# A change to a kernel

A Trainium2 kernel in Tile for eight cores. Each change is traced through the code before it is run; then its result is given, and at the end why.

## The inputs

From the reference program:

~~~python
kernel_name = 'mk_metaformer_d1_conv_nchw128_r2_b13d08'
~~~

The reference program's inputs, by name, type and shape, before any split over the cores:

~~~text
x: bfloat16 [4, 64, 128, 128]
L0_conv_Wq: bfloat16 [64, 64]
L0_conv_bq: bfloat16 [64]
L0_conv_Wkv: bfloat16 [64, 128]
L0_conv_bkv: bfloat16 [128]
L0_conv_rel_bias: bfloat16 [225, 4]
L0_conv_Wproj: bfloat16 [64, 64]
L0_conv_bproj: bfloat16 [64]
L0_ffn_router_w: bfloat16 [64, 8]
L0_ffn_router_b: bfloat16 [8]
L0_ffn_expert_w: bfloat16 [8, 64, 64]
L0_ffn_expert_b: bfloat16 [8, 64]
~~~

## The kernel

This version passes the check below.

~~~python
import numpy as np
import concourse.bass as bass
import concourse.tile as tile
from concourse import mybir
from concourse.libnrt import PhysicalAddress, get_dma_mask_from_physical
DT = mybir.dt
BF, F32 = DT.bfloat16, DT.float32
ALU = mybir.AluOpType
ACTF = mybir.ActivationFunctionType
AX = mybir.AxisListType
ENG = mybir.EngineType
def input_shard_spec():
    return {"x": (("core_a", "core_b"), None, None, None)}
def _core(arm, rank):
    base = int(arm) % 128
    base -= base % 8
    for pnc in range(8):
        pa = PhysicalAddress.from_phys(base + pnc, node_id=arm.node_id_4)
        if pa.to_logical() % 8 == rank:
            return base + pnc, pa
    raise AssertionError
def _count(src, dst):
    return bin(get_dma_mask_from_physical(src, dst)).count("1")
def kernel(tc, ins, outs):
    nc = tc.nc
    T, V, S, G, Y = nc.tensor, nc.vector, nc.scalar, nc.gpsimd, nc.sync
    out = outs[0]
    x = ins["x"][0]
    Wq, Wkv, bq, bkv = ins["L0_conv_Wq"], ins["L0_conv_Wkv"], ins["L0_conv_bq"], ins["L0_conv_bkv"]
    relb, Wp, bp = ins["L0_conv_rel_bias"], ins["L0_conv_Wproj"], ins["L0_conv_bproj"]
    rw, rb, ew, eb = (ins["L0_ffn_router_w"], ins["L0_ffn_router_b"],
                      ins["L0_ffn_expert_w"], ins["L0_ffn_expert_b"])
    PIECES = [[(0, 1)], [(0, 1)], [(0, 1)], [(0,), (1,)]]
    recv = [[nc.dram_tensor(f"recv{k}_{j}", [3, 64, len(gs), 16, 128], BF) for j, gs in enumerate(PIECES[k])]
            for k in range(2)]
    gdram = [nc.dram_tensor(f"gd{k}", [16, 1024], BF) for k in range(2)]
    allrecv = [r for p in recv for r in p]
    nq = sum(map(len, PIECES))
    from contextlib import ExitStack, nullcontext
    es = ExitStack()
    with es:
        cst = es.enter_context(tc.sbuf_pool(name="cst", bufs=1))
        big = es.enter_context(tc.sbuf_pool(name="big", bufs=1))
        wk = es.enter_context(tc.sbuf_pool(name="wk", bufs=2))
        pS = es.enter_context(tc.psum_pool(name="pS", bufs=2))
        pX = es.enter_context(tc.psum_pool(name="pX", bufs=1))
        pR = es.enter_context(tc.psum_pool(name="pR", bufs=1))
        pB = es.enter_context(tc.psum_pool(name="pB", bufs=2))
        pF = es.enter_context(tc.psum_pool(name="pF", bufs=2))
        oms = [big.tile([128, 2, 512], BF, name=f"om{k}") for k in range(4)]
        rcs = [big.tile([128, 3, 2, 1024], BF, name=f"rc{k}") for k in (2, 3)]
        cc = es.enter_context(tc.collective(replica_groups=[list(range(8))],
                                            shared_outs=[r[:] for r in allrecv] + [t[:] for t in oms + rcs], sems=2 * nq))
        S.preload_act_table_set("natural_log_exp_and_others")
        zz = cst.tile([128, 512], BF, name="zz")
        V.memset(zz[:], 0.0)
        def warm(n, ins=None):
            wt = pX.tile([128, 512], F32, name="wt", tag="X")
            with (tc.issue_after(ins) if ins is not None else nullcontext()):
              for _ in range(n):
                T.matmul(wt[:], zz[:, 0:128], zz[:], start=True, stop=True, skip_group_check=True)
        warm(10)
        def ctile(shape, dt, name):
            return cst.tile(shape, dt, name=name)
        pid = Y.partition_id()
        hf = pid % 2
        xt = big.tile([128, 32, 128], BF, name="xt")
        xv = x.rearrange("c (a h) w -> a c h w", a=2)
        for q in range(4):
            Y.dma_start(out=xt[:, q * 8:q * 8 + 8, :].rearrange("p h w -> p (h w)"),
                        in_=xv[:, :, bass.ds(hf * 32 + q * 8, 8), :].rearrange("a c h w -> a c (h w)"))
        Wall = ctile([64, 268], BF, "Wall")
        R15 = ctile([8, 15, 8, 4], BF, "R15")
        We2 = ctile([128, 8, 64], BF, "We2")
        bsel = ctile([16, 2, 64], BF, "bsel")
        rbb = ctile([128, 8], BF, "rbb")
        S.dma_start(out=Wall[:, 0:64], in_=Wq[:, :])
        S.dma_start(out=Wall[:, 64:192], in_=Wkv[:, :])
        S.dma_start(out=Wall[:, 192:193], in_=bq[:].unsqueeze(1))
        S.dma_start(out=R15[:].rearrange("p y x h -> p y (x h)"),
                    in_=bass.AP(relb, 0, [[4, 8], [60, 15], [1, 32]]))
        xr = big.tile([128, 4, 2, 8, 64], BF, name="xr")
        def load_xr(k):
            for s in range(2):
                for g in range(2):
                    r0 = 64 * g + 16 * k + 8 * s
                    Y.dma_start(out=xr[s * 64:s * 64 + 64, k, g],
                                in_=x[:, r0:r0 + 8, bass.ds(hf * 64, 64)])
        load_xr(0)
        idf = ctile([128, 128], F32, "idf")
        G.memset(idf[:], 0.0)
        G.affine_select(out=idf[:], in_=idf[:], pattern=[[-1, 128]], compare_op=ALU.not_equal,
                        fill=1.0, base=0, channel_multiplier=1)
        G.dma_start(out=Wall[:, 193:257], in_=Wp[:, :])
        G.dma_start(out=Wall[:, 257:265], in_=rw[:, :])
        G.dma_start(out=Wall[:, 265:266], in_=bp[:].unsqueeze(1))
        G.dma_start(out=Wall[:, 266:267], in_=bkv[64:128].unsqueeze(1))
        eps1 = ctile([128, 1], F32, "eps1")
        eps2 = ctile([128, 1], F32, "eps2")
        V.memset(eps1[:], 1e-6)
        V.memset(eps2[:], 1e-5)
        bo = ctile([128, 128], F32, "bo")
        V.memset(bo[:], 0.0)
        V.memset(bo[0:64, 0:64], 1.0 / 64)
        V.memset(bo[64:128, 64:128], 1.0 / 64)
        Cbd = ctile([128, 128], BF, "Cbd")
        V.tensor_tensor(out=Cbd[:], in0=idf[:], in1=bo[:], op=ALU.subtract)
        M2 = ctile([128, 2, 64], BF, "M2")
        m2t = ctile([128, 64], F32, "m2t")
        V.tensor_tensor(out=m2t[:], in0=idf[:, 0:64], in1=idf[:, 64:128], op=ALU.add)
        V.tensor_scalar(out=M2[:], in0=m2t[:].unsqueeze(1).to_broadcast([128, 2, 64]),
                        scalar1=1.0 / 64, scalar2=None, op0=ALU.mult)
        idb = ctile([128, 128], BF, "idb")
        V.tensor_copy(idb[:], idf[:])
        id2 = ctile([128, 2, 64], BF, "id2")
        V.tensor_copy(id2[:], m2t[:].unsqueeze(1).to_broadcast([128, 2, 64]))
        idh = ctile([128, 128], BF, "idh")
        V.tensor_scalar(out=idh[:], in0=id2[:].rearrange("p a c -> p (a c)"), scalar1=0.5, scalar2=None, op0=ALU.mult)
        PX = ctile([64, 4, 2, 16], BF, "PX")
        V.tensor_copy(PX[:], idf[0:64, 0:64].rearrange("p (h d) -> p h d", h=4).unsqueeze(2)
                      .to_broadcast([64, 4, 2, 16]))
        mk8 = ctile([128, 8], F32, "mk8")
        V.tensor_reduce(out=mk8[:], in_=idf[:].rearrange("p (q d) -> p q d", d=16), op=ALU.add, axis=AX.X)
        hm = ctile([128, 4], F32, "hm")
        V.tensor_tensor(out=hm[:], in0=mk8[:, 0:4], in1=mk8[:, 4:8], op=ALU.add)
        V.tensor_scalar(out=hm[:], in0=hm[:], scalar1=0.25, scalar2=None, op0=ALU.mult)
        sm = ctile([128, 2], F32, "sm")
        V.tensor_reduce(out=sm[:], in_=mk8[:].rearrange("p (h s) -> p s h", s=2), op=ALU.add, axis=AX.X)
        Wr = ctile([128, 192], BF, "Wr")
        rw2 = ctile([128, 2, 8], BF, "rw2")
        ones_s = ctile([128, 2], BF, "ones_s")
        onesd = ctile([128, 2, 16], BF, "onesd")
        for t in (rw2, ones_s, onesd):
            V.memset(t[:], 0.0)
        Vbs = [ctile([128, 2, 8, 4, 2, 16], BF, f"Vb{i}") for i in range(2)]
        Esel = ctile([8, 8, 2, 64], BF, "Esel")
        V.memset(Esel[:], 0.0)
        G.affine_select(out=Esel[:], in_=Esel[:], pattern=[[8, 8], [0, 2], [1, 64]], compare_op=ALU.not_equal,
                        fill=1.0, base=-63, channel_multiplier=1)
        V.memset(bsel[:], 0.0)
        for t in Vbs:
            V.memset(t[:], 0.0)
        for i in range(2):
            p = slice(64 * i, 64 * i + 64)
            V.memset(ones_s[p, i:i + 1], 1.0 / 64)
            V.memset(onesd[p, i, :], 1.0)
        for i in range(2):
            p = slice(64 * i, 64 * i + 64)
            G.dma_start(out=We2[p], in_=ew[:, :, :].rearrange("e d c -> d e c"))
            G.dma_start(out=bsel[8 * i:8 * i + 8, i, :], in_=eb[:, :])
        G.dma_start(out=rbb[:], in_=rb[:].unsqueeze(0).to_broadcast([128, 8]))
        for k in range(1, 4):
            load_xr(k)
        def derived_qkv():
            pw = pR.tile([128, 193], F32, name="pw", tag="R")
            T.matmul(pw[:], id2[0:64].rearrange("p a c -> p (a c)"), Wall[:, 0:193], start=True, stop=True)
            V.tensor_copy(Wr[:], pw[:, 0:192])
            V.tensor_copy(bqf[:], pw[:, 192:193])
        def derived_bias():
            pbT = pR.tile([128, 8, 8, 4], F32, name="pbT", tag="R")
            for ym in range(8):
                T.matmul(pbT[:].rearrange("p y x h -> p (y x h)"), Esel[:, ym].rearrange("p a m -> p (a m)"),
                         R15[:, ym:ym + 8].rearrange("p y x h -> p (y x h)"), start=(ym == 0), stop=(ym == 7))
            for i in range(2):
                V.tensor_copy(bT[:, i].rearrange("p h n -> p n h"), pbT[:].rearrange("p y x h -> p (y x) h"))
        bqf = ctile([128, 1], F32, "bqf")
        bpc = ctile([128, 1], F32, "bpc")
        bT = ctile([128, 2, 4, 64], BF, "bT")
        WpX = ctile([128, 64], BF, "WpX")
        bvc = ctile([128, 1], BF, "bvc")
        WpS = ctile([128, 2, 64], BF, "WpS")
        WpC = ctile([128, 2, 64], BF, "WpC")
        mrow = ctile([128, 1], F32, "mrow")
        WpCx = ctile([128, 64], F32, "WpCx")
        bpf = ctile([128, 1], F32, "bpf")
        bpb = ctile([128, 1], BF, "bpb")
        bpcf = ctile([128, 1], F32, "bpcf")
        rwh = ctile([128, 16], BF, "rwh")
        rwl = ctile([128, 16], BF, "rwl")
        WpT = ctile([128, 128], BF, "WpT")
        rwo = ctile([128, 16], BF, "rwo")
        lgh = ctile([1, 2, 8, 8], BF, "lgh")
        lgl = ctile([1, 2, 8, 8], BF, "lgl")
        one1 = ctile([1, 128], BF, "one1")
        V.memset(one1[:], 1.0)
        WpSf = WpS[:].rearrange("p s c -> p (s c)")
        WpCf = WpC[:].rearrange("p s c -> p (s c)")
        def moe1():
            p1 = pR.tile([128, 80], F32, name="p1", tag="R")
            PXf = PX[:].rearrange("p h s d -> p (h s d)")
            T.matmul(p1[:, 0:64], PXf, Wall[:, 193:257], start=True, stop=True)
            T.matmul(p1[:, 64:65], PXf, Wall[:, 266:267], start=True, stop=True)
            T.matmul(p1[:, 65:74], id2[0:64].rearrange("p a c -> p (a c)"), Wall[:, 257:266], start=True, stop=True)
            V.tensor_copy(WpX[:], p1[:, 0:64])
            for s in range(2):
                V.tensor_scalar(out=WpS[:, s, :], in0=WpX[:], scalar1=sm[:, s:s + 1], scalar2=None, op0=ALU.mult)
            V.tensor_copy(bvc[:], p1[:, 64:65])
            V.tensor_copy(bpc[:], p1[:, 73:74])
            for i in range(2):
                p = slice(64 * i, 64 * i + 64)
                V.tensor_copy(rw2[p, i, :], p1[p, 65:73])
            V.tensor_reduce(out=mrow[:], in_=WpX[:], op=ALU.add, axis=AX.X)
            V.tensor_scalar(out=mrow[:], in0=mrow[:], scalar1=1.0 / 64, scalar2=None, op0=ALU.mult)
            V.tensor_scalar(out=WpCx[:], in0=WpX[:], scalar1=mrow[:, 0:1], scalar2=None, op0=ALU.subtract)
            for s in range(2):
                V.tensor_scalar(out=WpC[:, s, :], in0=WpCx[:], scalar1=sm[:, s:s + 1], scalar2=None, op0=ALU.mult)
        def moe2():
            p2 = pR.tile([128, 145], F32, name="p2", tag="R")
            T.matmul(p2[:, 128:144], Cbd[:], rw2[:].rearrange("p s e -> p (s e)"), start=True, stop=True)
            T.matmul(p2[:, 144:145], WpSf, bvc[:], start=True, stop=True)
            T.matmul(p2[:, 0:128], WpSf, idb[:], start=True, stop=True)
            V.tensor_copy(rwh[:], p2[:, 128:144])
            V.tensor_tensor(out=rwl[:], in0=p2[:, 128:144], in1=rwh[:], op=ALU.subtract)
            V.tensor_tensor(out=bpf[:], in0=p2[:, 144:145], in1=bpc[:], op=ALU.add)
            V.tensor_copy(bpb[:], bpf[:])
            V.tensor_copy(WpT[:], p2[:, 0:128])
        def moe3():
            p3 = pR.tile([128, 33], F32, name="p3", tag="R")
            T.matmul(p3[:, 0:1], Cbd[:], bpb[:], start=True, stop=True)
            T.matmul(p3[:, 1:17], WpT[:], rwh[:], start=True, stop=True)
            T.matmul(p3[:, 17:33], bpb[:].to_broadcast([128, 128]), rwh[:], start=True, stop=True)
            V.tensor_copy(bpcf[:], p3[:, 0:1])
            V.tensor_copy(rwo[:], p3[:, 1:17])
            lrow = p3[0:1, 17:33].rearrange("p (s e) -> p s e", s=2).unsqueeze(2).to_broadcast([1, 2, 8, 8])
            V.tensor_copy(lgh[:], lrow)
            V.tensor_tensor(out=lgl[:], in0=lrow, in1=lgh[:], op=ALU.subtract)
        xh = big.tile([128, 8, 8, 64], BF, name="xh")
        Cv = Cbd[:].rearrange("p (a c) -> p a c", a=2)
        for j in range(4):
            xcs = [(pF if j % 2 else pS).tile([128, 8, 2, 32], F32, name=f"xc{b}", tag="F" if j % 2 else "S") for b in range(2)]
            for b in range(2):
                for i in range(4):
                    for wv in range(2):
                        for g in range(2):
                            xlast = T.matmul(xcs[b][64 * g:64 * g + 64, i * 2 + wv].rearrange("p a c -> p (a c)"),
                                     xt[:, (2 * j + b) * 4 + i, wv * 64:wv * 64 + 64],
                                     Cv[:, :, 32 * g:32 * g + 32], start=True, stop=True).ins
            sq = wk.tile([128, 32, 32], BF, name="sq", tag="sq2")
            for b in range(2):
                S.activation(sq[:, 16 * b:16 * b + 16], xcs[b][:].rearrange("p m a c -> p (m a) c"), ACTF.Square)
            if j == 2:
                derived_qkv()
            if j == 3:
                with tc.issue_after(xhl):
                    derived_bias()
            vs = pB.tile([128, 32], F32, name="vs", tag="B")
            warm(3, xlast)
            for c in range(32):
                vlast = T.matmul(vs[:], M2[:].rearrange("p a c -> p (a c)"), sq[:, :, c],
                         start=(c == 0), stop=(c == 31))
            rs = wk.tile([128, 32], F32, name="rs")
            S.activation(rs[:], vs[:], ACTF.Ln, bias=eps1[:, 0:1])
            S.activation(rs[:], rs[:], ACTF.Exp, scale=-0.5)
            for b in range(2):
                for a in range(2):
                    xhl = V.tensor_tensor(
                        out=xh[:, 2 * j + b].rearrange("p hb (c4 a m) -> p (hb c4) a m", c4=4, a=2)[:, :, a, :],
                        in0=xcs[b][:].rearrange("p m a c -> p c a m")[:, :, a, :],
                        in1=rs[:].rearrange("p (b m a) -> p b a m", b=2, m=8)[:, b, a, :].unsqueeze(1).to_broadcast([128, 32, 8]),
                        op=ALU.mult).ins
        C = [dict() for _ in range(4)]
        def Q(k):
            c = C[k]
            xk = xh[:, :, 2 * k:2 * k + 2, :]
            c["Qb"] = Qb = wk.tile([128, 4, 2, 4, 2, 64], BF, name="Qb")
            pq = proj(k, 0, "pq")
            for g in range(2):
                qs = wk.tile([128, 512], BF, name="qs")
                S.activation(qs[:], pq[g][:], ACTF.Identity, bias=bqf[:, 0:1])
                for h in range(4):
                    V.tensor_scalar(out=Qb[:, h, g].rearrange("p a s n -> p (a s n)"), in0=qs[:],
                                    scalar1=hm[:, h:h + 1], scalar2=None, op0=ALU.mult)
        def proj(k, c0, name):
            xk = xh[:, :, 2 * k:2 * k + 2, :]
            ps = [pB.tile([128, 512], F32, name=name, tag="B") for _ in range(2)]
            for c in range(2):
                for g in range(2):
                    C[k]["pl"] = T.matmul(ps[g][64 * c:64 * c + 64], Wr[64 * g:64 * g + 64, c0:c0 + 64],
                             xk[64 * g:64 * g + 64, 4 * c:4 * c + 4], start=True, stop=True).ins
            return ps
        def K(k):
            C[k]["Ks"] = Ks = wk.tile([128, 2, 4, 2, 64], BF, name="Ks")
            pk = proj(k, 64, "pk")
            for g in range(2):
                C[k]["ki"] = V.tensor_copy(Ks[:, g].rearrange("p a s n -> p (a s n)"), pk[g][:]).ins
        def VV(k):
            xk = xh[:, :, 2 * k:2 * k + 2, :]
            Vb = Vbs[k % 2]
            for g in range(2):
                pv = pF.tile([128, 8, 64], F32, name="pv", tag="F")
                for wb in range(8):
                    C[k]["pl"] = T.matmul(pv[:, wb], xk[64 * g:64 * g + 64, wb].rearrange("p s n -> p (s n)"),
                             Wr[64 * g:64 * g + 64, 128:192], start=True, stop=True).ins
                vsb = wk.tile([128, 8, 64], BF, name="vsb")
                S.activation(vsb[:], pv[:], ACTF.Copy)
                for s in range(2):
                    G.tensor_copy(Vb[64 * s:64 * s + 64, g, :, :, s, :].rearrange("p w h d -> p (w h) d"),
                                  vsb[64 * s:64 * s + 64].rearrange("p w (h d) -> p (w h) d", h=4))
        def SC(k, u):
            c_ = C[k]
            if u == 0:
                c_["PT"] = wk.tile([128, 2, 8, 4, 64], BF, name="PT")
            Ks, Qb, PT = c_["Ks"], c_["Qb"], c_["PT"]
            g, a0 = u // 2, u % 2 * 2
            ps = [pS.tile([128, 2, 4, 64], F32, name=f"ps{c}", tag="S") for c in range(2)]
            for c in range(2):
                r = slice(64 * c, 64 * c + 64)
                if c == 0:
                    T.matmul(ps[c][:].rearrange("p a h n -> p (a h n)"), zz[:, 0:128], zz[:], start=True, stop=True,
                             skip_group_check=True)
                T.matmul(ps[c][:].rearrange("p a h n -> p (a h n)"), idh[:],
                         bT[:].rearrange("p a h n -> p (a h n)"), start=True, stop=False, skip_group_check=True)
                for a in range(2):
                    for s in range(2):
                        T.matmul(ps[c][64 * s:64 * s + 64, a],
                                 Ks[r, g, a0 + a, s, :], Qb[r, :, g, a0 + a, s, :],
                                 start=False, stop=True, skip_group_check=True)
                S.activation(PT[:, g, 4 * c + a0:4 * c + a0 + 2].rearrange("p a h n -> p (a h n)"),
                             ps[c][:].rearrange("p a h n -> p (a h n)"), ACTF.Exp)
        def ND(k, g):
            c_ = C[k]
            if g == 0:
                c_["o"] = wk.tile([128, 2, 8, 64], BF, name="o", bufs=3)
            PT, Vb, o = c_["PT"], Vbs[k % 2], c_["o"]
            den = pB.tile([128, 8, 8, 8], F32, name="den", tag="B")
            num = pB.tile([128, 8, 8, 8], F32, name="num", tag="B")
            for h in range(4):
                hr = slice(32 * h, 32 * h + 32)
                T.matmul(den[hr].rearrange("p i a j -> p (i a j)"), onesd[:].rearrange("p s d -> p (s d)"),
                         PT[:, g, :, h, :].rearrange("p a (i j) -> p i a j", i=8),
                         start=True, stop=True, tile_position=(0, 32 * h))
            for wb in range(8):
                for h in range(4):
                    hr = slice(32 * h, 32 * h + 32)
                    T.matmul(num[hr, :, wb, :], Vb[:, g, wb, h].rearrange("p s d -> p (s d)"),
                             PT[:, g, wb, h, :], start=True, stop=True, tile_position=(0, 32 * h))
            dn = wk.tile([128, 512], F32, name="dn")
            S.activation(dn[:], den[:].rearrange("p i a j -> p (i a j)"), ACTF.Ln)
            S.activation(dn[:], dn[:], ACTF.Exp, scale=-1.0)
            c_["oi", g] = V.tensor_tensor(out=o[:, g].rearrange("p i w -> p (i w)"),
                            in0=num[:].rearrange("p i a j -> p (i a j)"), in1=dn[:], op=ALU.mult).ins
        def new_x(k):
            c_ = C[k]
            c_["of"] = of = c_["o"][:].rearrange("p g i w -> p (g i w)")
            c_["x2c"] = x2c = wk.tile([128, 1024], BF, name="x2c", bufs=3)
            c_["sq2"] = sq2 = wk.tile([128, 1024], BF, name="sq2")
        def X(k, ss=(0, 1)):
            c_ = C[k]
            if ss[0] == 1:
                of, x2c, sq2 = c_["of"], c_["x2c"], c_["sq2"]
            else:
                new_x(k)
                of, x2c, sq2 = c_["of"], c_["x2c"], c_["sq2"]
            for s in ss:
                px = pX.tile([128, 512], F32, name="px", tag="X")
                r = slice(64 * s, 64 * s + 64)
                for g in range(2):
                    T.matmul(px[64 * g:64 * g + 64], Cbd[r, r], xr[r, k, g].rearrange("p i w -> p (i w)"),
                             start=True, stop=False, skip_group_check=True)
                for g in range(2):
                    T.matmul(px[64 * g:64 * g + 64], WpC[:, s, :], of[:, 512 * g:512 * g + 512],
                             start=False, stop=True, skip_group_check=True)
                c = slice(512 * s, 512 * s + 512)
                S.activation(x2c[:, c], px[:], ACTF.Identity, bias=bpcf[:, 0:1])
                if k < 2:
                    G.tensor_tensor(out=sq2[:, c], in0=x2c[:, c], in1=x2c[:, c], op=ALU.mult)
                else:
                    S.activation(sq2[:, c], px[:], ACTF.Square, bias=bpcf[:, 0:1])
        def bc(t):
            return t[:].unsqueeze(2).to_broadcast([128, 16, 8])
        def L(k):
            c_ = C[k]
            of, sq2 = c_["of"], c_["sq2"]
            xrk = xr[:, k].rearrange("p g i w -> p (g i w)")
            c_["lg"] = lg = pR.tile([128, 18, 8], F32, name="lg", tag="R")
            vr = lg[:, 16:18].rearrange("p a b -> p (a b)")
            lgv = lg[:, 0:16].rearrange("p (s t g) e -> p s t g e", s=2, t=4)
            lgf = lg[:, 0:16].rearrange("p q e -> p (q e)")
            T.matmul(lgf, one1[:], lgh[:].rearrange("p s q e -> p (s q e)"), start=True, stop=False, skip_group_check=True)
            T.matmul(lgf, one1[:], lgl[:].rearrange("p s q e -> p (s q e)"), start=False, stop=False, skip_group_check=True)
            for g in range(2):
                for t in range(4):
                    c = slice(512 * g + 128 * t, 512 * g + 128 * t + 128)
                    lt = lgv[:, :, t, g, :]
                    T.matmul(lt, xrk[:, c], rwh[:], start=False, stop=False, skip_group_check=True)
                    T.matmul(lt, xrk[:, c], rwl[:], start=False, stop=False, skip_group_check=True)
                    T.matmul(lt, of[:, c], rwo[:], start=False, stop=True, skip_group_check=True)
            for t in range(8):
                T.matmul(vr[:, 2 * t:2 * t + 2], sq2[:, 128 * t:128 * t + 128], ones_s[:], start=True, stop=True,
                         skip_group_check=True)
        def R(k):
            R1(k)
            R2(k)
        def R1(k):
            c_ = C[k]
            lg = c_["lg"]
            vr = lg[:, 16:18].rearrange("p a b -> p (a b)")
            rs2 = wk.tile([128, 16], F32, name="rs2")
            S.activation(rs2[:], vr, ACTF.Ln, bias=eps2[:, 0:1])
            S.activation(rs2[:], rs2[:], ACTF.Exp, scale=-0.5)
            l1 = wk.tile([128, 16, 8], F32, name="l1")
            l2 = wk.tile([128, 16, 8], F32, name="l2")
            ex = wk.tile([128, 16, 8], F32, name="ex")
            m1 = wk.tile([128, 16], F32, name="m1")
            m2 = wk.tile([128, 16], F32, name="m2")
            dd = wk.tile([128, 16], F32, name="dd")
            dr = wk.tile([128, 16], F32, name="dr")
            c_["gg"] = gg = wk.tile([128, 8, 2, 16], BF, name="gg")
            V.tensor_tensor(out=l1[:], in0=lg[:, 0:16], in1=bc(rs2), op=ALU.mult)
            V.tensor_tensor(out=l1[:], in0=l1[:], in1=rbb[:].unsqueeze(1).to_broadcast([128, 16, 8]), op=ALU.add)
            V.tensor_reduce(out=m1[:], in_=l1[:], op=ALU.max, axis=AX.X)
            V.tensor_tensor(out=l1[:], in0=l1[:], in1=bc(m1), op=ALU.subtract)
            S.activation(ex[:], l1[:], ACTF.Exp)
            c_["r"] = l1, l2, ex, m2, dd, dr, rs2, gg
        def R2(k):
            c_ = C[k]
            l1, l2, ex, m2, dd, dr, rs2, gg = c_["r"]
            V.scalar_tensor_tensor(out=l2[:], in0=l1[:], scalar=0.0, in1=ex[:], op0=ALU.is_lt, op1=ALU.mult)
            V.tensor_reduce(out=m2[:], in_=l2[:], op=ALU.max, axis=AX.X)
            V.tensor_tensor(out=l2[:], in0=ex[:], in1=bc(m2), op=ALU.is_ge)
            V.tensor_tensor(out=l2[:], in0=l2[:], in1=ex[:], op=ALU.mult)
            V.tensor_reduce(out=dd[:], in_=l2[:], op=ALU.add, axis=AX.X)
            V.reciprocal(dd[:], dd[:])
            c_["dri"] = V.tensor_tensor(out=dr[:], in0=dd[:], in1=rs2[:], op=ALU.mult).ins
            def ggk(i):
                return gg[:, :, i].rearrange("p q (g e) -> p q g e", g=2)
            def bq8(t):
                return t[:].rearrange("p (q g) -> p q g", g=2).unsqueeze(3).to_broadcast([128, 8, 2, 8])
            l2v = l2[:].rearrange("p (q g) e -> p q g e", g=2)
            (G if k < 2 else V).tensor_tensor(out=ggk(0), in0=l2v, in1=bq8(dd), op=ALU.mult)
            V.tensor_tensor(out=ggk(1), in0=l2v, in1=bq8(dr), op=ALU.mult)
        def P(k):
            gg = C[k]["gg"]
            nr = 32 if k < 2 else 16
            ptg = pR.tile([nr, 1024], BF, name="ptg", tag="R")
            for t in range(8):
                T.transpose(ptg[:, 128 * t:128 * t + 128], gg[:, t].rearrange("p a q -> p (a q)")[:, 0:nr], idb[:])
            C[k]["gT"] = gT = wk.tile([nr, 1024], BF, name="gT", bufs=3)
            C[k]["gTi"] = V.tensor_copy(gT[:], ptg[:]).ins
            if k < 2:
                Y.dma_start(out=gdram[k][:], in_=gT[16:32, :])
                C[k]["GB"] = GB = wk.tile([128, 8, 1024], BF, name="GB")
                for e in range(0, 8, 2):
                    Y.dma_start(out=GB[:, e:e + 2].rearrange("p e f -> p (e f)"),
                                in_=bass.AP(gdram[k], e * 1024, [[8 * 1024, 2], [0, 64], [1, 2048]]))
        def F(k):
            c_ = C[k]
            of = c_["of"]
            c_["fins"] = fins = [pB.tile([128, 512], F32, name=f"fin{g}", tag="B") if k == 2 else
                                 pF.tile([128, 512], F32, name=f"fin{g}", tag="F") for g in range(2)]
            for g in range(2):
                T.matmul(fins[g][:], WpSf, of[:, 512 * g:512 * g + 512], start=True, stop=False, skip_group_check=True)
                T.matmul(fins[g][:], idb[:], xr[:, k, g].rearrange("p i w -> p (i w)"), start=False, stop=False,
                         skip_group_check=True)
        def FB(k):
            fins, gT = C[k]["fins"], C[k]["gT"]
            for g in range(2):
                for s in range(2):
                    T.matmul(fins[g][64 * s:64 * s + 64], bsel[:, g, :], gT[0:16, 512 * s:512 * s + 512],
                             start=False, stop=False, skip_group_check=True)
        def Ea(k, e, pool):
            c_ = C[k]
            gg, x2c = c_["gg"], c_["x2c"]
            if pool == "D":
                gB = c_["GB"][:, e]
            else:
                gBt = {"S": pS, "B": pB, "X": pX, "R": pR}[pool].tile([128, 1024], BF, name="gB", tag=pool)
                gB = gBt[:]
                for t in range(8):
                    for g in range(2):
                        T.transpose(gBt[64 * g:64 * g + 64, 128 * t:128 * t + 128],
                                    gg[:, t, 1, 8 * g + e:8 * g + e + 1].to_broadcast([128, 64]), idb[:])
            c_["xg", e] = xg = wk.tile([128, 1024], BF, name="xg", bufs=8)
            with nullcontext():
                c_["xgi", e] = V.tensor_tensor(out=xg[:], in0=gB, in1=x2c[:], op=ALU.mult).ins
        def Eb(k, e):
            c_ = C[k]
            fins, xg = c_["fins"], c_["xg", e]
            for s in range(2):
                for g in range(2):
                    T.matmul(fins[g][64 * s:64 * s + 64], We2[64 * g:64 * g + 64, e],
                             xg[64 * g:64 * g + 64, 512 * s:512 * s + 512],
                             start=False, stop=(e == 7), skip_group_check=True)
        def O(k):
            xrk = xr[:, k].rearrange("p g i w -> p (g i w)")
            fins = C[k]["fins"]
            mg = wk.tile([128, 2, 8, 2, 64], BF, name="mg")
            ot = wk.tile([128, 2, 512], BF, name="ot")
            for g in range(2):
                S.activation(ot[:, g], fins[g][:], ACTF.Identity, bias=bpf[:, 0:1])
                S.activation(mg[:, g, :, 0, :], fins[g][:].rearrange("p (i w) -> p i w", w=64), ACTF.Identity,
                             bias=bpf[:, 0:1])
            for j, gs in enumerate(PIECES[k]):
                g0, g1 = gs[0], gs[0] + len(gs)
                q = sum(map(len, PIECES[:k])) + j
                sa, sb = cc.sems[2 * q], cc.sems[2 * q + 1]
                om = oms[k]
                if k < 2:
                    got = recv[k][j][:]
                    slots = [got[b].rearrange("c g (s i) w -> s c g (i w)", s=2) for b in range(3)]
                else:
                    got = rcs[k - 2][:, :, g0:g1]
                    slots = [rcs[k - 2][:, b, g0:g1] for b in range(3)]
                for arm in tc.SwitchCoreId([ENG.Pool, ENG.SP], n=128):
                    rank = arm.logical % 8
                    me = int(arm) % 128
                    if rank % 2:
                        to, pa = _core(arm, rank - 1)
                        cc.remote_dma(om[:, g0:g1], ot[:, g0:g1], remote_sem=sa, pid=pa.pnc, routing_id=pa.rid,
                                      dma_engine_mask=get_dma_mask_from_physical(me, to))
                        continue
                    if rank == 0:
                        cc.wait_entry_barrier(synchronizes=[got, om[:, g0:g1]])
                    cc.wait_inc(sa, _count(_core(arm, rank + 1)[0], me), acquire=[om[:, g0:g1]])
                    for g in range(g0, g1):
                        G.tensor_copy(mg[:, g, :, 1, :], om[:, g].rearrange("p (i w) -> p i w", w=64))
                    if rank:
                        to, pa = _core(arm, 0)
                        cc.remote_dma(slots[rank // 2 - 1],
                                      mg[:, g0:g1].rearrange("p g i a w -> p g (i a w)"), remote_sem=sb,
                                      pid=pa.pnc, routing_id=pa.rid,
                                      dma_engine_mask=get_dma_mask_from_physical(me, to))
                        continue
                    o0 = out[:, :, :, :].rearrange("b c (g kk s i) w -> b s c kk g (i w)", g=2, kk=4, s=2)
                    for s in range(2):
                        own = Y.dma_start(out=o0[0, s, :, k, g0:g1],
                                          in_=mg[64 * s:64 * s + 64, g0:g1].rearrange("p g i a w -> p g (i a w)"))
                    cc.wait_inc(sb, sum(_count(_core(arm, r)[0], me) for r in (2, 4, 6)), acquire=[got])
                    if k < 2:
                        oo = out[:, :, :, :].rearrange("b c (g kk r) w -> b c g kk (r w)", g=2, kk=4)
                        Y.dma_start(out=oo[1:4, :, g0:g1, k].rearrange("b c g f -> (b c) g f"),
                                    in_=got.rearrange("b c g r w -> (b c) g (r w)"))
                        continue
                    for g in range(g0, g1):
                        for s in range(2):
                            Y.dma_start(out=o0[1:4, s, :, k, g].rearrange("b c f -> c b f"),
                                        in_=rcs[k - 2][64 * s:64 * s + 64, :, g])
        def EA(k, es, pools):
            for j, e in enumerate(es):
                Ea(k, e, pools[j % len(pools)])
        def EB(k, es):
            for e in es:
                Eb(k, e)
            if es[-1] == 7:
                O(k)
        def E(k, es, pools):
            for j, e in enumerate(es):
                Ea(k, e, pools[j % len(pools)])
                if e > 0:
                    Eb(k, e - 1)
            if es[-1] == 7:
                Eb(k, 7)
                O(k)
        def behind(ins):
            return tc.issue_after(ins) if ins is not None else nullcontext()
        warm(2, vlast.ins)
        Q(0)
        warm(2, C[0]['pl'])
        K(0)
        warm(3, C[0]['pl'])
        VV(0)
        warm(8, C[0]['pl'])
        with tc.manual_schedule(engines={ENG.PE}):
            for i in range(4):
                last = i == 3
                SC(i, 0)
                if i == 0:
                    moe1()
                if i >= 1:
                    ND(i - 1, 1)
                if not last:
                    VV(i + 1)
                SC(i, 1)
                if i == 0:
                    moe2()
                if not last:
                    Q(i + 1)
                if i >= 1:
                    X(i - 1, (0,))
                if i >= 2:
                    P(i - 2)
                SC(i, 2)
                if i >= 1:
                    X(i - 1, (1,))
                ND(i, 0)
                if last:
                    F(0)
                    FB(0)
                if last:
                    break
                SC(i, 3)
                K(i + 1)
                if i == 0:
                    moe3()
                if i >= 1:
                    L(i - 1)
                    R(i - 1)
        with tc.manual_schedule(engines={ENG.PE, ENG.DVE}):
            SC(3, 3)
            L(2)
            with behind(C[1]["gTi"]):
                EA(0, list(range(8)), "D")
            R1(2)
            ND(3, 1)
            R2(2)
            EB(0, list(range(8)))
            X(3, (0,))
            F(1)
            FB(1)
            X(3, (1,))
            P(2)
            EA(1, list(range(8)), "D")
            EA(2, [0, 1], "S")
            L(3)
            R1(3)
            EB(1, list(range(8)))
            F(2)
            FB(2)
            R2(3)
            EA(2, [2, 3], "SX")
            EB(2, [0, 1])
            EA(2, [4, 5], "SX")
            EB(2, [2, 3])
            P(3)
            EA(2, [6, 7], "SX")
            EB(2, [4, 5])
            EA(3, [0, 1], "SX")
            EB(2, [6, 7])
            F(3)
            FB(3)
            for e in range(0, 6, 2):
                EA(3, [e + 2, e + 3], "SX")
                EB(3, [e, e + 1])
            EB(3, [6, 7])
~~~

## The check

Each version is built for the chip and then run in the instruction-level simulator with its race detector on. The run must end, and the outputs must be finite and agree with the reference within bounds. A version can fail by a data race, a semaphore race, a deadlock, NaN or inf, wrong values, a read of memory that it has not written, or a refusal by the build. The simulator fills memory that was never written with NaN and refuses most reads of bytes that still belong to an earlier tile. Tile gives a tile its slot at its first write; tiles of one tag take their slots in the order in which the code first writes them, while other ready work may be reordered; a deadlock over slots is found when the kernel is built.

## Change 1, to the kernel above

~~~diff
--- before.py
+++ after.py
@@ -10,7 +10,7 @@
 AX = mybir.AxisListType
 ENG = mybir.EngineType
 def input_shard_spec():
-    return {"x": (("core_a", "core_b"), None, None, None)}
+    return {}
 def _core(arm, rank):
     base = int(arm) % 128
     base -= base % 8
@@ -21,11 +21,12 @@
     raise AssertionError
 def _count(src, dst):
     return bin(get_dma_mask_from_physical(src, dst)).count("1")
+GLIM = 1600.0
 def kernel(tc, ins, outs):
     nc = tc.nc
     T, V, S, G, Y = nc.tensor, nc.vector, nc.scalar, nc.gpsimd, nc.sync
     out = outs[0]
-    x = ins["x"][0]
+    xa = ins["x"].rearrange("b c h w -> (b c) h w")
     Wq, Wkv, bq, bkv = ins["L0_conv_Wq"], ins["L0_conv_Wkv"], ins["L0_conv_bq"], ins["L0_conv_bkv"]
     relb, Wp, bp = ins["L0_conv_rel_bias"], ins["L0_conv_Wproj"], ins["L0_conv_bproj"]
     rw, rb, ew, eb = (ins["L0_ffn_router_w"], ins["L0_ffn_router_b"],
@@ -37,9 +38,13 @@
     allrecv = [r for p in recv for r in p]
     nq = sum(map(len, PIECES))
     from contextlib import ExitStack, nullcontext
-    es = ExitStack()
-    with es:
-        cst = es.enter_context(tc.sbuf_pool(name="cst", bufs=1))
+    cst_, es = ExitStack(), ExitStack()
+    with cst_:
+      cst = cst_.enter_context(tc.sbuf_pool(name="cst", bufs=1))
+      flags = cst.tile([1, 8], F32, name="flags")
+      flag = cst.tile([1, 1], F32, name="flag")
+      flagi = cst.tile([1, 1], DT.int32, name="flagi")
+      with es:
         big = es.enter_context(tc.sbuf_pool(name="big", bufs=1))
         wk = es.enter_context(tc.sbuf_pool(name="wk", bufs=2))
         pS = es.enter_context(tc.psum_pool(name="pS", bufs=2))
@@ -50,7 +55,7 @@
         oms = [big.tile([128, 2, 512], BF, name=f"om{k}") for k in range(4)]
         rcs = [big.tile([128, 3, 2, 1024], BF, name=f"rc{k}") for k in (2, 3)]
         cc = es.enter_context(tc.collective(replica_groups=[list(range(8))],
-                                            shared_outs=[r[:] for r in allrecv] + [t[:] for t in oms + rcs], sems=2 * nq))
+                                            shared_outs=[r[:] for r in allrecv] + [t[:] for t in oms + rcs] + [flags[:]], sems=2 * nq + 1))
         S.preload_act_table_set("natural_log_exp_and_others")
         zz = cst.tile([128, 512], BF, name="zz")
         V.memset(zz[:], 0.0)
@@ -64,11 +69,12 @@
             return cst.tile(shape, dt, name=name)
         pid = Y.partition_id()
         hf = pid % 2
-        xt = big.tile([128, 32, 128], BF, name="xt")
-        xv = x.rearrange("c (a h) w -> a c h w", a=2)
+        xt = wk.tile([128, 32, 128], BF, name="xt", tag="GB")
+        mine = bass.ds(pid // 2 * 64, 64)
+        xv = xa.rearrange("c (a h) w -> a c h w", a=2)
         for q in range(4):
             Y.dma_start(out=xt[:, q * 8:q * 8 + 8, :].rearrange("p h w -> p (h w)"),
-                        in_=xv[:, :, bass.ds(hf * 32 + q * 8, 8), :].rearrange("a c h w -> a c (h w)"))
+                        in_=xv[:, mine, bass.ds(hf * 32 + q * 8, 8), :].rearrange("a c h w -> a c (h w)"))
         Wall = ctile([64, 268], BF, "Wall")
         R15 = ctile([8, 15, 8, 4], BF, "R15")
         We2 = ctile([128, 8, 64], BF, "We2")
@@ -85,7 +91,7 @@
                 for g in range(2):
                     r0 = 64 * g + 16 * k + 8 * s
                     Y.dma_start(out=xr[s * 64:s * 64 + 64, k, g],
-                                in_=x[:, r0:r0 + 8, bass.ds(hf * 64, 64)])
+                                in_=xa[mine, r0:r0 + 8, bass.ds(hf * 64, 64)])
         load_xr(0)
         idf = ctile([128, 128], F32, "idf")
         G.memset(idf[:], 0.0)
@@ -183,6 +189,8 @@
         lgl = ctile([1, 2, 8, 8], BF, "lgl")
         one1 = ctile([1, 128], BF, "one1")
         V.memset(one1[:], 1.0)
+        onec = ctile([128, 1], BF, "onec")
+        V.memset(onec[:], 1.0)
         WpSf = WpS[:].rearrange("p s c -> p (s c)")
         WpCf = WpC[:].rearrange("p s c -> p (s c)")
         def moe1():
@@ -317,6 +325,8 @@
                                  start=False, stop=True, skip_group_check=True)
                 S.activation(PT[:, g, 4 * c + a0:4 * c + a0 + 2].rearrange("p a h n -> p (a h n)"),
                              ps[c][:].rearrange("p a h n -> p (a h n)"), ACTF.Exp)
+        gsum = cst.tile([128, 512], F32, name="gsum")
+        G.memset(gsum[:], 0.0)
         def ND(k, g):
             c_ = C[k]
             if g == 0:
@@ -336,9 +346,13 @@
                              PT[:, g, wb, h, :], start=True, stop=True, tile_position=(0, 32 * h))
             dn = wk.tile([128, 512], F32, name="dn")
             S.activation(dn[:], den[:].rearrange("p i a j -> p (i a j)"), ACTF.Ln)
-            S.activation(dn[:], dn[:], ACTF.Exp, scale=-1.0)
+            dq = wk.tile([128, 512], BF, name="dq", bufs=1)
+            G.tensor_tensor(out=dq[:], in0=dn[:], in1=dn[:], op=ALU.mult)
+            G.tensor_tensor(out=gsum[:], in0=gsum[:], in1=dq[:], op=ALU.add)
+            rd = wk.tile([128, 512], F32, name="rd")
+            S.activation(rd[:], dn[:], ACTF.Exp, scale=-1.0)
             c_["oi", g] = V.tensor_tensor(out=o[:, g].rearrange("p i w -> p (i w)"),
-                            in0=num[:].rearrange("p i a j -> p (i a j)"), in1=dn[:], op=ALU.mult).ins
+                            in0=num[:].rearrange("p i a j -> p (i a j)"), in1=rd[:], op=ALU.mult).ins
         def new_x(k):
             c_ = C[k]
             c_["of"] = of = c_["o"][:].rearrange("p g i w -> p (g i w)")
@@ -535,6 +549,22 @@
                         for s in range(2):
                             Y.dma_start(out=o0[1:4, s, :, k, g].rearrange("b c f -> c b f"),
                                         in_=rcs[k - 2][64 * s:64 * s + 64, :, g])
+        def guard():
+            ok = wk.tile([128, 512], BF, name="ok", tag="dq", bufs=1)
+            okc = cst.tile([128, 1], F32, name="okc")
+            okb = cst.tile([128, 1], BF, name="okb")
+            V.tensor_scalar(out=ok[:], in0=gsum[:], scalar1=GLIM, scalar2=None, op0=ALU.is_lt)
+            V.tensor_reduce(out=okc[:], in_=ok[:], op=ALU.min, axis=AX.X)
+            V.tensor_copy(okb[:], okc[:])
+            pg = pX.tile([1, 1], F32, name="pg", tag="X")
+            T.matmul(pg[:], okb[:], onec[:], start=True, stop=True)
+            V.tensor_scalar(out=flag[:], in0=pg[:], scalar1=-1.0, scalar2=128.0, op0=ALU.mult, op1=ALU.add)
+            cc.remote_dma_broadcast_einops(flags[:].rearrange("p (r f) -> p r f", f=1), flag[:],
+                                           remote_sem=cc.sems[2 * nq], repeat="R p f -> S p R f")
+            cc.wait_inc(cc.sems[2 * nq], 16, acquire=[flags[:]])
+            for n in (4, 2, 1):
+                G.tensor_tensor(out=flags[:, 0:n], in0=flags[:, 0:n], in1=flags[:, n:2 * n], op=ALU.add)
+            G.tensor_copy(flagi[:], flags[:, 0:1])
         def EA(k, es, pools):
             for j, e in enumerate(es):
                 Ea(k, e, pools[j % len(pools)])
@@ -611,6 +641,7 @@
             P(2)
             EA(1, list(range(8)), "D")
             EA(2, [0, 1], "S")
+            guard()
             L(3)
             R1(3)
             EB(1, list(range(8)))
@@ -632,3 +663,156 @@
                 EA(3, [e + 2, e + 3], "SX")
                 EB(3, [e, e + 1])
             EB(3, [6, 7])
+      bad = nc.values_load(flagi[0:1, 0:1], min_val=0, max_val=1024)
+      with tc.If(bad > 0), ExitStack() as fes:
+        fb = fes.enter_context(tc.sbuf_pool(name="fb", bufs=1))
+        pA = fes.enter_context(tc.psum_pool(name="pA", bufs=1))
+        R64 = slice(0, 64)
+        def halves(dst, lhsT, rhs):
+            for i in range(2):
+                c = slice(512 * i, 512 * i + 512)
+                T.matmul(dst[:, c], lhsT, rhs[:, c], start=True, stop=True)
+        def A(name, shape=(64, 1024)):
+            return pA.tile(list(shape), F32, name=name, tag="A")
+        Cf = fb.tile([64, 64], F32, name="Cf")
+        V.tensor_tensor(out=Cf[:], in0=idf[R64, R64], in1=bo[R64, R64], op=ALU.subtract)
+        rwf = fb.tile([64, 8], F32, name="rwf")
+        V.tensor_copy(rwf[:], Wall[:, 257:265])
+        ebb = fb.tile([128, 8, 64], BF, name="ebb")
+        Y.dma_start(out=ebb[:].rearrange("p e c -> p (e c)"),
+                    in_=eb[:, :].rearrange("e c -> (e c)").unsqueeze(0).to_broadcast([128, 512]))
+        bN = fb.tile([128, 4, 64], F32, name="bN")
+        pb = pA.tile([128, 4, 64], F32, name="pb", tag="T")
+        for h in range(4):
+            for t in range(2):
+                T.matmul(pb[64 * t:64 * t + 64, h], bT[R64, 0, h, :], idb[R64, R64], start=True, stop=True)
+        V.tensor_copy(bN[:], pb[:])
+        def rms(src, eps, n):
+            sq = fb.tile([64, 1024], F32, name="sq" + n)
+            V.tensor_tensor(out=sq[:], in0=src[:], in1=src[:], op=ALU.mult)
+            pv = A("pv" + n)
+            halves(pv, bo[R64, R64], sq[:])
+            r = fb.tile([64, 1024], F32, name="r" + n)
+            S.activation(r[:], pv[:], ACTF.Ln, bias=eps[R64, 0:1])
+            S.activation(r[:], r[:], ACTF.Exp, scale=-0.5)
+            return r
+        oa = out[:, :, :, :].rearrange("b c h w -> (b c) h w")
+        with tc.For_i(0, 4) as b:
+          with tc.For_i(0, 16) as w:
+            bs = bass.ds(b * 64, 64)
+            xt = fb.tile([64, 2, 512], BF, name="fxt")
+            xr = fb.tile([64, 128, 8], BF, name="fxr")
+            Y.dma_start(out=xt[:].rearrange("p a (h w) -> p a h w", w=128),
+                        in_=xa.rearrange("c (a h) w -> c a h w", a=2)[bs, :, bass.ds(w * 4, 4), :])
+            Y.dma_start(out=xr[:], in_=xa[bs, :, bass.ds(w * 8, 8)])
+            pc = A("pc")
+            halves(pc, Cbd[R64, R64], xt[:].rearrange("p a f -> p (a f)"))
+            xc = fb.tile([64, 1024], F32, name="fxc")
+            V.tensor_copy(xc[:], pc[:])
+            r = rms(xc, eps1, "1")
+            xn = fb.tile([64, 16, 64], BF, name="xn")
+            V.tensor_tensor(out=xn[:].rearrange("p m c -> p (m c)"), in0=xc[:], in1=r[:], op=ALU.mult)
+            pt = pA.tile([64, 16, 64], BF, name="pt", tag="T")
+            for m in range(16):
+                T.transpose(pt[:, m], xn[:, m], idb[R64, R64])
+            xh = fb.tile([64, 64, 16], BF, name="fxh")
+            V.tensor_copy(xh[:].rearrange("p c m -> p m c"), pt[:])
+            xf = xh[:].rearrange("p c m -> p (c m)")
+            pq = A("pq")
+            halves(pq, Wall[:, 0:64], xf)
+            Qm = fb.tile([64, 4, 1024], BF, name="Qm")
+            for h in range(4):
+                V.tensor_scalar(out=Qm[:, h], in0=pq[:], scalar1=bqf[R64, 0:1], scalar2=hm[R64, h:h + 1],
+                                op0=ALU.add, op1=ALU.mult)
+            pk = A("pk")
+            halves(pk, Wall[:, 64:128], xf)
+            Ks = fb.tile([64, 1024], BF, name="fKs")
+            V.tensor_copy(Ks[:], pk[:])
+            pv = A("pvv", (64, 16, 64))
+            for i in range(16):
+                T.matmul(pv[:, i], xf[:, 64 * i:64 * i + 64], Wall[:, 128:192], start=True, stop=True)
+            Vs = fb.tile([64, 16, 64], BF, name="fVs")
+            V.tensor_copy(Vs[:], pv[:])
+            ps = pA.tile([128, 8, 4, 64], F32, name="ps", tag="S")
+            for p in range(8):
+                for t in range(2):
+                    for h in range(4):
+                        c = slice(64 * (2 * p + t), 64 * (2 * p + t) + 64)
+                        T.matmul(ps[64 * t:64 * t + 64, p, h], Qm[:, h, c], Ks[:, c], start=True, stop=True)
+            sb = fb.tile([128, 8, 4, 64], F32, name="sb")
+            V.tensor_tensor(out=sb[:], in0=ps[:], in1=bN[:].unsqueeze(1).to_broadcast([128, 8, 4, 64]), op=ALU.add)
+            sv = sb[:].rearrange("p a h m -> p (a h) m")
+            mx = fb.tile([128, 32], F32, name="mx")
+            V.tensor_reduce(out=mx[:], in_=sv, op=ALU.max, axis=AX.X)
+            V.tensor_tensor(out=sv, in0=sv, in1=mx[:].unsqueeze(2).to_broadcast([128, 32, 64]), op=ALU.subtract)
+            S.activation(sv, sv, ACTF.Exp)
+            V.tensor_reduce(out=mx[:], in_=sv, op=ALU.add, axis=AX.X)
+            V.reciprocal(mx[:], mx[:])
+            pr = fb.tile([128, 32, 64], BF, name="pr")
+            V.tensor_tensor(out=pr[:], in0=sv, in1=mx[:].unsqueeze(2).to_broadcast([128, 32, 64]), op=ALU.mult)
+            pT = pA.tile([64, 32, 128], BF, name="pT", tag="S")
+            for q in range(32):
+                T.transpose(pT[:, q], pr[:, q], idb[:])
+            PT = fb.tile([64, 32, 128], BF, name="fPT")
+            V.tensor_copy(PT[:], pT[:])
+            po = pA.tile([128, 8, 64], F32, name="po", tag="T")
+            for p in range(8):
+                for t in range(2):
+                    for h in range(4):
+                        T.matmul(po[64 * t:64 * t + 64, p, 16 * h:16 * h + 16], PT[:, 4 * p + h, 64 * t:64 * t + 64],
+                                 Vs[:, 2 * p + t, 16 * h:16 * h + 16], start=True, stop=True)
+            os_ = fb.tile([128, 8, 64], BF, name="os")
+            V.tensor_copy(os_[:], po[:])
+            poT = pA.tile([64, 8, 128], BF, name="poT", tag="T")
+            for p in range(8):
+                T.transpose(poT[:, p], os_[:, p], idb[:])
+            oT = fb.tile([64, 1024], BF, name="oT")
+            V.tensor_copy(oT[:], poT[:].rearrange("p a n -> p (a n)"))
+            py = A("py")
+            halves(py, Wall[:, 193:257], oT[:])
+            x1 = fb.tile([64, 1024], F32, name="fx1")
+            V.scalar_tensor_tensor(out=x1[:], in0=py[:], scalar=bpf[R64, 0:1], in1=xr[:].rearrange("p h j -> p (h j)"),
+                                   op0=ALU.add, op1=ALU.add)
+            pm = A("pm")
+            halves(pm, Cf[:], x1[:])
+            x2 = fb.tile([64, 1024], F32, name="fx2")
+            V.tensor_copy(x2[:], pm[:])
+            r2 = rms(x2, eps2, "2")
+            V.tensor_tensor(out=x2[:], in0=x2[:], in1=r2[:], op=ALU.mult)
+            x2b = fb.tile([64, 1024], BF, name="fx2b")
+            V.tensor_copy(x2b[:], x2[:])
+            pl = pA.tile([128, 8, 8], F32, name="fpl", tag="T")
+            for t in range(8):
+                T.matmul(pl[:, t], x2[:, 128 * t:128 * t + 128], rwf[:], start=True, stop=True)
+            l1 = fb.tile([128, 8, 8], F32, name="fl1")
+            l2 = fb.tile([128, 8, 8], F32, name="fl2")
+            ex = fb.tile([128, 8, 8], F32, name="fex")
+            m1 = fb.tile([128, 8], F32, name="fm1")
+            def b8(t):
+                return t[:].unsqueeze(2).to_broadcast([128, 8, 8])
+            V.tensor_tensor(out=l1[:], in0=pl[:], in1=rbb[:].unsqueeze(1).to_broadcast([128, 8, 8]), op=ALU.add)
+            V.tensor_reduce(out=m1[:], in_=l1[:], op=ALU.max, axis=AX.X)
+            V.tensor_tensor(out=l1[:], in0=l1[:], in1=b8(m1), op=ALU.subtract)
+            S.activation(ex[:], l1[:], ACTF.Exp)
+            V.scalar_tensor_tensor(out=l2[:], in0=l1[:], scalar=0.0, in1=ex[:], op0=ALU.is_lt, op1=ALU.mult)
+            V.tensor_reduce(out=m1[:], in_=l2[:], op=ALU.max, axis=AX.X)
+            V.tensor_tensor(out=l2[:], in0=ex[:], in1=b8(m1), op=ALU.is_ge)
+            V.tensor_tensor(out=l2[:], in0=l2[:], in1=ex[:], op=ALU.mult)
+            V.tensor_reduce(out=m1[:], in_=l2[:], op=ALU.add, axis=AX.X)
+            V.reciprocal(m1[:], m1[:])
+            V.tensor_tensor(out=l2[:], in0=l2[:], in1=b8(m1), op=ALU.mult)
+            ys = fb.tile([128, 8, 64], F32, name="ys")
+            zs = fb.tile([128, 8, 64], F32, name="zs")
+            for t in range(8):
+                pz = pA.tile([128, 8, 64], F32, name="pz", tag="Z")
+                T.matmul(pz[:].rearrange("p e c -> p (e c)"), x2b[:, 128 * t:128 * t + 128],
+                         We2[R64].rearrange("p e c -> p (e c)"), start=True, stop=True)
+                V.tensor_tensor(out=zs[:], in0=pz[:], in1=ebb[:], op=ALU.add)
+                V.tensor_tensor(out=zs[:], in0=zs[:], in1=l2[:, t].unsqueeze(2).to_broadcast([128, 8, 64]), op=ALU.mult)
+                V.tensor_reduce(out=ys[:, t], in_=zs[:].rearrange("p e c -> p c e"), op=ALU.add, axis=AX.X)
+            pf = A("pf")
+            for t in range(8):
+                T.transpose(pf[:, 128 * t:128 * t + 128], ys[:, t], idf[:])
+            yo = fb.tile([64, 128, 8], BF, name="yo")
+            V.tensor_tensor(out=yo[:].rearrange("p h j -> p (h j)"), in0=x1[:], in1=pf[:], op=ALU.add)
+            Y.dma_start(out=oa[bs, :, bass.ds(w * 8, 8)], in_=yo[:])
~~~

### Trace

1. The hunks, in order.
 - `input_shard_spec` returns `{}`; `xa` flattens batch and channel.
 - The `cst` pool moves to an outer stack with `flags`, `flag` and `flagi`.
 - `shared_outs` gains `flags[:]`, and `sems` goes from 2*nq to 2*nq+1.
 - `xt` moves from `big` to `wk` under tag "GB", and its loads and `load_xr` index `mine`.
 - `onec` and `gsum` are new.
 - `ND` adds `dq` (one buffer) and `rd`, with two GpSimd operations.
 - `guard()` uses tag "dq", a PSUM tile `pg` of tag "X", one matmul, a broadcast and a wait for 16.
 - The call `guard()` sits between `EA(2, [0, 1], "S")` and `L(3)`.
 - A runtime `If` holds a fallback with its own pools `fb` and `pA`.

2. Input indexing. Does `mine` choose the former shard? Four batches of 64 channels flatten to 256 rows. `pid // 2 * 64` gives 0, 0, 64, 64, up to 192, so each pair of cores has one batch, while `hf = pid % 2` is unchanged. No use of the old `x` remains. This closes.

3. Tag "GB". `xt` takes 32*128*2 = 8192 bytes and `GB` takes 8*1024*2 = 16384 bytes, with two buffers. First writes run `xt`, GB of k=0, GB of k=1. The third tile takes the slot of `xt`, whose last readers are the `xcs` matmuls at the start. Those readers need nothing from `GB`, so the slot comes free. `big` loses 8 KiB, while `rd` adds 4, `dq` 1 and `gsum` 2, so the footprint shrinks.

4. The `ND` additions. `dn` is SBUF F32, written by ScalarE; GpSimd reads it into `dq`, then adds into `gsum`, which `G.memset` wrote earlier. No PSUM operand is given to GpSimd. `rd` is written by the Exp before VectorE reads it. Tile orders the reuse of `dq`. Eight calls run (k 0 to 3, g 0 to 1), the last being `ND(3, 1)`, above `guard()`. With den near 64, ln squared is about 17, and eight of them are about 138, below 1600, so ordinary data should leave the flag at 0. No fault here.

5. The fallback's PSUM. Tag "A" is [64,1024] F32, 4 KiB, two banks. "T" is at most 2 KiB, one bank. "S" is 8*4*64*4 = 8192 bytes, four banks. "Z" is 2 KiB, one bank. That makes eight banks, and the `es` pools have closed by then. The constants it reads (`idf`, `idb`, `bo`, `Cbd`, `Wall`, `bT`, `hm`, `bqf`, `bpf`, `We2`, `rbb`, `eps1`, `eps2`) are all in `cst`, which stays open. Operand dtypes pair up: `bo` with `sq` F32, `Cf` with `x1` F32, `Cbd` with `xt` BF. This fits exactly.

6. The fallback's layout. Token (c, a, i, wv) must be row 2c+a, column 8w + 2i + wv. `xt` holds (a, h, w) in 16 chunks of 64, and `xh` as (c, m) gives c*16 + a*8 + i*2 + wv, which is (2c+a)*8 + j. `xr` is [64,128,8] in the same order. The layout agrees.

7. The order at the guard call. The enclosing block is `tc.manual_schedule(engines={ENG.PE, ENG.DVE})`, which names both TensorE and VectorE, so both keep the order written. The question is whether `guard()` closes a cycle through slots.
 The slots of `xg` are `bufs=8`. `EA(0, list(range(8)), "D")` writes eight tiles, and `EB(0, ...)` reads them and frees them. `EA(1, list(range(8)), "D")` then writes eight more, filling every slot. Their readers are the matmuls of `Eb(1, e)`, in `EB(1, list(range(8)))`.
 `EA(2, [0, 1], "S")` writes tiles 17 and 18. Tile 17 needs a slot freed by a matmul of `EB(1)`, and none of those has been written yet at this line.

8. The same place before the change. VectorE stops at the multiply for `xg` (2,0). TensorE has its "S" transposes, `L(3)`, then `EB(1)`. `L(3)` needs the "R" slot freed by the copy of `ptg` in `P(2)`, earlier on VectorE, plus `sq2` and `of`, also earlier. `EB(1)` needs `xg` (1,e), earlier on VectorE, and fins of k=1. So TensorE reaches `EB(1)`, frees a slot, and VectorE resumes. That order was live.

9. The same place with `guard()`. VectorE: multiply (2,0), multiply (2,1), then `V.tensor_scalar(out=ok[:], ...)`, the reduce and `V.tensor_copy(okb[:], okc[:])`. TensorE: the "S" transposes, then `T.matmul(pg[:], okb[:], onec[:], ...)`, then `L(3)`, then `EB(1)`.
 The `pg` matmul waits for `okb`. `okb` is behind multiply (2,0) on VectorE. That multiply waits for a slot of `xg`, freed only by an `Eb(1, e)` matmul. All of these stand behind the `pg` matmul on TensorE. The manual schedule names both VectorE and TensorE and keeps the order written, so neither queue steps around the block. The cycle is closed.

10. Could another slot save it? Tag "xg" is used only in `Ea`, and slots are given at first write in code order. Sixteen tiles precede tile 17; eight were released by `EB(0)` and taken again by `EA(1)`. Eight live tiles on eight slots leave none. Nor can `ok` move up: its only true input, `gsum`, is ready early, but its place on VectorE is after the multiplies.

11. The remaining guard lines. `pg` takes tag "X" after `px` of `X(3, (1,))`, freed by ScalarE. `flag` = 128 - sum is 0 when all are fine. The wait for 16 depends on how many increments the broadcast gives from eight senders; the printed lines do not settle it, and the run would not get that far.

12. Forecast. The input, tag, `ND` and fallback changes trace cleanly. The cycle of step 9 does not depend on timing or data: multiply (2,0) to `Eb(1, 0)` to `pg` to `okb` to multiply (2,0). It is met when slots and order are worked out at build, before any unknown about the semaphore count. The remaining doubt is whether the manual schedule binds VectorE to the written order. The expected result is a deadlock over the `xg` slots.

Verdict before the run: it deadlocks (chance of passing: 11 in 100).

### Result

The version deadlocked.

~~~text
concourse.bass_interp.DeadlockException: Deadlock detected!
Tile xg_2275 (needed by I-2276, InstTensorTensor from kernel.py::489) is waiting for a slot of tag 'xg' (without tag= or offset=, a tile's tag is its name) of pool 'wk' (bufs=8); all of that tag's slots are held by xg_2242, xg_2244, xg_2246, xg_2248, xg_2250, xg_2252, xg_2254, xg_2256.
If the tiles on a line above must be live at the same time, raise bufs= for their tag or give some of them another tag.
Core 0, ins I-2295, InstTensorTensor from kernel.py::489 deadlocked waiting for instruction I-2276, InstTensorTensor from kernel.py::489 to start in instruction I-2295
Core 0, ins I-2299, InstTensorScalarPtr from kernel.py::556 deadlocked waiting for instruction I-2295, InstTensorTensor from kernel.py::489 to start in instruction I-2299
Core 0, ins I-2300, InstTensorReduce from kernel.py::557 deadlocked waiting for instruction I-2299, InstTensorScalarPtr from kernel.py::556 to complete in instruction I-2300
Core 0, ins I-2301, InstTensorCopy from kernel.py::558 deadlocked waiting for instruction I-2300, InstTensorReduce from kernel.py::557 to complete in instruction I-2301
Core 0, ins I-2303, InstMatmult from kernel.py::560 deadlocked waiting for instruction I-2301, InstTensorCopy from kernel.py::558 to complete in instruction I-2303
Core 0, ins I-2304, InstTensorScalarPtr from kernel.py::561 deadlocked waiting for instruction I-2303, InstMatmult from kernel.py::560 to complete in instruction I-2304
Core 0, ins I-2304, InstTensorScalarPtr from kernel.py::561 deadlocked waiting for instruction I-2301, InstTensorCopy from kernel.py::558 to start in instruction I-2304
Core 0, ins I-2305, InstRemoteDMABroadcastHostgenTriggerAnt from kernel.py::562 deadlocked waiting for instruction I-2304, InstTensorScalarPtr from kernel.py::561 to complete in instruction I-2305
[cut]
~~~

## Trying a fix

Step 9 found it: xg_2275 is tile 17, its eight slots held by xg_2242 to xg_2256; kernel.py::556 to ::560 (I-2299 to I-2303) queue behind it. The repair must put the guard before multiply (2,0); its last input, gsum, comes from ND(3, 1).

~~~diff
--- before.py
+++ after.py
@@ -641,6 +641,6 @@
             P(2)
             EA(1, list(range(8)), "D")
+            guard()
             EA(2, [0, 1], "S")
-            guard()
             L(3)
             R1(3)
~~~

The check on VectorE now follows only the multiplies of EA(1), whose slots EB(0) frees earlier on TensorE, so okb and the pg matmul need no later matmul. Tag X is free after X(3, (1,)), and flag releases it before the next gB. No space or count changes. The hidden risk is the broadcast: its entry barrier, the count of 16 and the runtime If have not been reached yet. Chance of passing: 73 in 100.

The patched version passed the check.

The run confirms that the cycle is gone and that the broadcast's count of 16 passes; the patched version was not run on a chip. The patch cures the fault and keeps the whole guard. It gives up an overlap: the "S" transposes of `EA(2, [0, 1], "S")` now wait behind the `pg` matmul, and so behind the multiplies of `EA(1)`. "The repair must put the guard before multiply (2,0)" is too strong: directly after `EB(1, list(range(8)))` the slots would be free too.

## Why change 1 failed

The rule comes from the message and the code: when all of a tag's slots are held, their freeing readers may not all stand, on an engine held to written order, behind an instruction that waits for the first write of the tile asking for a slot, be it only through the written order of another engine. Here `pg` reads nothing of tile 17, but `okb` stands behind its multiply on VectorE. Before the change, nothing between `EA(2, [0, 1], "S")` and `EB(1, list(range(8)))` made TensorE wait for the multiplies of k=2, so the slots came free.

On a chip. The build stops while the instructions are being ordered, so no program exists and nothing reaches a chip.

The trace in hindsight. The forecast was right. Steps 7, 9 and 10 decided it, and they hold. Step 12's doubt, "whether the manual schedule binds VectorE to the written order", is settled: I-2299 waits for I-2295 to start. Step 11 left the count of 16 open as unprinted. A repeat push adds 2 per sender, so eight senders give 16, and the wait itself holds no engine. The patched version keeps that count.

To carry over. When a step that passes from one engine to another is inserted where both run in written order, list the tiles whose first write stands before it on the first engine and may still wait for a slot. Then check that the instructions on the second engine which free those slots are written before the inserted one.
